# A change to a kernel

A Trainium2 kernel in raw Bass for eight cores. Each change is traced through the code before it is run; then its result is given, and at the end why.

## The inputs

From the reference program:

~~~python
kernel_name = 'mk_decoder_preln_d2_seqx_r8_732a14'
~~~

The reference program's inputs, by name, type and shape, before any split over the cores:

~~~text
x: float32 [8, 256, 128]
ctx_768: float32 [8, 512, 96]
L0_attn_Wqkv: float32 [128, 384]
L0_attn_Wproj: float32 [128, 128]
L0_attn_lambda_q1: float32 [64]
L0_attn_lambda_k1: float32 [64]
L0_attn_lambda_q2: float32 [64]
L0_attn_lambda_k2: float32 [64]
L0_xattn_Wq: float32 [128, 128]
L0_xattn_bq: float32 [128]
L0_xattn_Wk: float32 [96, 128]
L0_xattn_bk: float32 [128]
L0_xattn_Wv: float32 [96, 128]
L0_xattn_bv: float32 [128]
L0_xattn_Wo: float32 [128, 128]
L0_xattn_bo: float32 [128]
L0_ffn_w1: float32 [512, 128]
L0_ffn_b1: float32 [512]
L0_ffn_w2: float32 [128, 512]
L0_ffn_b2: float32 [128]
L1_attn_Wq: float32 [128, 128]
L1_attn_Wk: float32 [128, 128]
L1_attn_Wv: float32 [128, 128]
L1_attn_Wo: float32 [128, 128]
L1_xattn_Wq: float32 [128, 128]
L1_xattn_bq: float32 [128]
L1_xattn_Wk: float32 [96, 128]
L1_xattn_bk: float32 [128]
L1_xattn_Wv: float32 [96, 128]
L1_xattn_bv: float32 [128]
L1_xattn_W1: float32 [128, 256]
L1_xattn_b1: float32 [256]
L1_xattn_W2: float32 [256, 128]
L1_xattn_b2: float32 [128]
L1_ffn_w_gate: int32 [384, 128]
L1_ffn_w_up: int32 [384, 128]
L1_ffn_w_down: int32 [128, 384]
~~~

## The kernel

This version passes the check below. Parts that the changes do not touch are left out, as marked.

~~~python
import math
from contextlib import ExitStack
import numpy as np
import concourse.bass as bass
from concourse import mybir
F32 = mybir.dt.float32
BF16 = mybir.dt.bfloat16
I32 = mybir.dt.int32
ALU = mybir.AluOpType
ACT = mybir.ActivationFunctionType
AX = mybir.AxisListType
NCORES = 8
P = 128
B, S, D = 8, 256, 128
SC, DC = 512, 96
HD = 8
TILES = S // P
LN_EPS = 1e-5
EPS = 1e-6
SCALE = 1.0 / math.sqrt(HD)
LAMBDA_INIT = 0.8 - 0.6 * math.exp(-0.3 * 1)
MASKED = -1e30
NPART = 3
Q_PARTS = (0, 1, 2, 0, 1, 0)
K_PARTS = (0, 1, 0, 1, 0, 2)
Q_RUNS = ((0, 0, 3), (3, 0, 2), (5, 0, 1))
K_RUNS = ((0, 0, 2), (2, 0, 2), (4, 0, 1), (5, 2, 1))
STACK = len(Q_PARTS) * HD
ROWS = STACK + NPART
VW = 32
QH, KVH = 32, 8
# ... lines 32 to 38 left out
WARM = dict(a0=42, c0=8, a1=48, c1=28)
W_A0 = dict(qk=0, v=320, ident=384, proj=512, projp=640, end=768)
COL = dict(c0q=0, c0k=1, c1q=2, c1k=3, f1=4, m1=8)
ROW = dict(c0v=0, c0o=1, f1=2, c1v=3, m2=4)
class Config:
    pass
def attention_config(kind):
# ... lines 46 to 48 left out
    c.key_tiles = SC // P if kind == "cross" else S // P
# ... lines 50 to 108 left out
def build_program(nc):
# ... lines 110 to 112 left out
    ctx_all = dram_in("ctx_all", [B, DC, SC])
# ... lines 114 to 126 left out
    with ctx:
# ... lines 128 to 131 left out
        def sems(prefix, names):
            return {n: sem(f"{prefix}_{n}") for n in names.split()}
        def scratch(name, shape, dt):
            return nc.dram_tensor(name, shape, dt, kind="Internal").ap()
        ps = ctx.enter_context(nc.psum_tensor("ps", [P, 8, 512], F32))
# ... lines 137 to 149 left out
        pair = sb("pair", [P, 2, 2, 4, HD])
        mx = sb("mx", [P, 64])
        m_parts = sb("m_parts", [P, 2, NPART * 16], BF16)
# ... lines 153 to 159 left out
        sq = sb("sq", [P, TILES, D])
# ... lines 161 to 163 left out
        stage = sb("stage", [P, 2 * (B * S * D // P + (B - 1) * SC)], BF16)
        q_stage, k_stage = stage[0:STACK, 0:QH * S], stage[0:STACK, QH * S:(QH + KVH) * S]
        qs, ks_a0 = sb("qs", [P, QH * S], BF16), sb("ks_a0", [P, KVH * S], BF16)
        qc, ks_a1 = sb("qc", [P, 16 * S], BF16), qs[:, 16 * S:32 * S]
        ks_c = sb("ks_c", [P, 16 * SC], BF16)
        q_stack = dict(a0=qs, c0=qc, a1=qs[:, 0:16 * S], c1=qc)
        k_stack = dict(a0=ks_a0, c0=ks_c, a1=ks_a1, c1=ks_c)
        vaug = dict(a0=sb("v_a0", [P, 16, VW]), c0=sb("v_c", [P, 64, VW]), a1=sb("v_a1", [P, 32, VW]))
        vaug["c1"] = vaug["c0"]
        v_nat = sb("v_nat", [P, TILES, 64])
        parts = dict(a0=sb("parts_a0", [P, 3, NPART, S], BF16), ck=sb("parts_ck", [P, 2, NPART, SC], BF16),
                     qk=sb("parts_qk", [P, 2, NPART, S], BF16))
        rest = dict(a0=sb("rest_a0", [P, 3, S]), ck=sb("rest_ck", [P, 2, SC]), qk=sb("rest_qk", [P, 2, S]))
# ... lines 177 to 191 left out
        alpha = sb("alpha", [P, FH1 + D])
        ones = sb("ones", [P, P])
        ctxT = sb("ctxT", [DC, SC])
        NX = B * S * D // P
        chk = stage[:, :].bitcast(F32)
        diag = sq
        both = sb("both", [P, 3])
        bounds = sb("bounds", [P, 5])
        safe = sb("safe", [P, 1], I32)
        o_own, x_gen = (hid[:, i, :].rearrange("p (t d) -> p t d", d=D) for i in range(2))
# ... lines 202 to 210 stand in the diff
        NORM = "own mv sd xn tp xT"
# ... lines 212 to 220 stand in the diff
        KV = " q_in k_in v_in"
        ATT_MAX = " s_mm s_max m_split m_tp m_ev row0 row1 row2 row3"
        late_att = sems("late", ATT + ATT_MAX)
        att = dict(a0=sems("a0", ATT + KV + ATT_MAX + " order order_late o_add"), **{k: late_att | sems(k, KV) for k in ("c0", "a1", "c1")})
        TAIL = "o_tp o_ev mm mm_ev mm2 add"
        tail_a0 = sems("tail_a0", TAIL)
        late_tail = sems("tail", TAIL)
        tail = dict(a0=(tail_a0, 0), c0=(late_tail, 0), a1=(late_tail, 1), c1=(late_tail, 2))
        ffn = sems("ffn", "up act hid out add")
        ffn_base = dict(f1=(0, 0, 0), c1=(4, 4, 1), f2=(6, 6, 2))
        prep = sems("prep", "lam_sum lam_exp abs alpha alpha_ev f1 f2")
        hyp = sems("hyp", "v e")
        flag_of = sems("flag", "gram both mm safe")
        gen = sems("gen", "turn scan x ctx mm h low l k_st k_in verdict v")
        TURN = {what: i + 1 for i, what in enumerate(("scores", "seen", "clip", "exp", "p", "tp", "pT", "av", "o"))}
# ... lines 236 to 240 left out
        cfg = dict(a0=attention_config("causal"), c0=attention_config("cross"),
                   a1=attention_config("hyper"), c1=attention_config("cross"))
        cfg["a0"].before = dict.fromkeys(("steps", "groups", "fills", "units", "maxed"), 0)
        before = dict(cfg["a0"].before)
        for k in ("c0", "a1", "c1"):
# ... lines 246 to 253 left out
        def split_max(eng, op, A, c, u, count):
            n = c.unit_cols
            src, pt, left = mx[:, u * n:(u + 1) * n], m_parts[:, u % 2, 0:NPART * n].rearrange("p (a n) -> p a n", n=n), m_rest[:, u % 2, 0:n]
            op.tensor_copy(pt[:, 0, :], src).then_inc(A["m_split"], 1)
            eng.wait_ge(A["m_split"], 4 * count - 3)
            op.tensor_tensor(left, src, pt[:, 0, :], ALU.subtract).then_inc(A["m_split"], 1)
            eng.wait_ge(A["m_split"], 4 * count - 2)
            op.tensor_copy(pt[:, 1, :], left).then_inc(A["m_split"], 1)
            eng.wait_ge(A["m_split"], 4 * count - 1)
            op.tensor_tensor(pt[:, 2, :], left, pt[:, 1, :], ALU.subtract).then_inc(A["m_split"], 1)
        def reordered(u, v):
# ... lines 265 to 270 stand in the diff
            def keep_warm(b, count):
                for _ in range(count):
                    nc.tensor.matmul(bank(b), identb[:, :], mask_qk[:, :, :].rearrange("p a b -> p (a b)"), start=True, stop=True)
            def norm_pe(k, r=0):
                N, base = norm[k]
                n = base + r
                pe.wait_ge(N["xn"], TILES * (n + 1))
                for j in range(TILES):
                    last = nc.tensor.transpose(bank(7)[:, j * P:(j + 1) * P], xn[:, j, :], ident)
                last.then_inc(N["tp"], 1)
                pe.wait_ge(N["xT"], n + 1)
            def project_a0(r=0):
                J = split_a0
                for i in range(2):
                    nc.tensor.matmul(bank(i)[:, 0:S], wa0[:, i * P:(i + 1) * P], xT[:, :], start=True, stop=True)\
                        .then_inc(J["mm"], 1)
                nc.tensor.matmul(bank(2)[0:64, 0:S], wa0[:, 256:320], xT[:, :], start=True, stop=True).then_inc(J["mm"], 1)
# ... lines 288 to 290 left out
                last.then_inc(J["v_mm"], 1)
            def project_ctx(i, b):
                J = split_ck
                nc.tensor.matmul(bank(b), w_ctx[:, 2 * i * D:(2 * i + 1) * D], ctxT[:, :], start=True, stop=True)\
                    .then_inc(J["mm"], 1)
                for kt in range(SC // P):
                    last = nc.tensor.matmul(bank(b + 1)[:, kt * P:(kt + 1) * P], ctxT[:, kt * P:(kt + 1) * P],
                                            w_ctx[:, (2 * i + 1) * D:(2 * i + 2) * D], start=True, stop=True)
                last.then_inc(J["v_mm"], 1)
            def project_query(k, r=0):
                w = (w_c0 if k == "c0" else w_c1)[:, 0:D]
                J, _ = split_q[k]
                nc.tensor.matmul(bank(0)[:, 0:S], w, xT[:, :], start=True, stop=True).then_inc(J["mm"], 1)
            def score_fill(k, f, n=STACK):
                c = cfg[k]
                o, q, kk = bank(4 + f % 2), q_stack[k][0:n, :], k_stack[k][0:n, :]
                if c.kind == "cross":
                    h, qt = divmod(f, TILES)
                    return nc.tensor.matmul(o, q[:, h * S + qt * P:h * S + (qt + 1) * P], kk[:, h * SC:(h + 1) * SC],
# ... lines 310 to 324 left out
            def scores(k, t):
                c = cfg[k]
                slot, q, kk = ps[:, 2 * (t % 2):2 * (t % 2) + 2, :], q_stack[k][:, :], k_stack[k][:, :]
                if c.kind == "cross":
                    flat = slot.rearrange("p a n -> p (a n)")
                    for kt in range(c.key_tiles):
                        last = nc.tensor.matmul(flat[:, kt * S:(kt + 1) * S], kk[:, t * SC + kt * P:t * SC + (kt + 1) * P],
                                                q[:, t * S:(t + 1) * S], start=True, stop=True)
                    return last
                for j in range(2):
                    h, o = 2 * t + j, slot[:, j, :]
                    qh = q[:, h * S:(h + 1) * S]
                    if c.kind == "hyper":
# ... lines 338 to 340 left out
                        continue
# ... lines 342 to 362 left out
                        else:
                            block_, first = (h // 4) * 2 + kt, (j % 2) * 512
                            rhs = pr[:, first:first + S] if kt == 0 else pr[:, first + S:first + S + P]
                            o = o if kt == 0 else av[32 * j:32 * j + 32, P:S]
                        last = nc.tensor.matmul(o, vaug[k][:, block_, :], rhs, start=(kt == 0), stop=(kt == c.key_tiles - 1),
                                                skip_group_check=True)
                return last
            def attention_pe(k, r=0):
                c, A = cfg[k], att[k]
                f0, t0, g0, u0 = counts(k, r)
                row = [A[f"row{u}"] for u in range(4)] if c.has_max else []
# ... lines 374 to 381 stand in the diff
                        if k == "a0" and i in (6, 12, 18):
                            pe.wait_ge(A["order_late"], 3 * r + i // 6)
                        if i >= 2:
                            pe.wait_ge(A["s_max"], f0 + i - 1)
                        score_fill(k, i, P if r == 0 else STACK).then_inc(A["s_mm"], 1)
                        if i < c.unit_fills + c.lead:
                            keep_warm(6, 1 if k == "a0" else 2 if i >= c.unit_fills else 1)
                    elif what == "max_turn":
                        pe.wait_ge(A["m_split"], 4 * (u0 + i + 1))
                        if max_turned:
                            pe.wait_ge(A["m_ev"], max_turned)
# ... lines 393 to 396 left out
                        nc.tensor.matmul(bank(7)[0:NPART * n, S:S + P], m_parts[:, i % 2, 0:NPART * n], identb[:, :],
                                         start=True, stop=True, skip_group_check=True).then_inc(A["m_tp"], 1)
                    elif what == "step":
                        if c.has_max and i == 0:
                            keep_warm(6, c.warm)
                        if c.has_max and i % c.unit_steps == 0:
                            pe.wait_ge(row[i // c.unit_steps], 16 * (r + 1 + c.before["maxed"]))
# ... lines 404 to 430 left out
            def tail_pe(k, r=0):
                (T, base), A, c = tail[k], att[k], cfg[k]
                n = base + r
# ... lines 434 to 437 left out
                if k == "c1":
                    return
                wt = dict(a0=wa0[:, W_A0["proj"]:W_A0["proj"] + D], c0=w_c0[:, D:2 * D], a1=w_h[:, 3, :])[k]
# ... lines 441 to 443 left out
                last.then_inc(T["mm"], 1)
# ... lines 445 to 461 left out
            def mlp_pe(k, src, w1, w2, tiles):
                for ht in range(tiles):
                    nc.tensor.matmul(bank(ht)[:, 0:S], w1[:, ht * P:(ht + 1) * P], src, start=True, stop=True)\
# ... lines 465 to 473 left out
            def hyper_split_pe():
                J = split_a1
                for i in range(2):
                    nc.tensor.matmul(bank(4 + i)[:, 0:S], w_h[:, i, :], xT[:, :], start=True, stop=True).then_inc(J["mm"], 1)
# ... lines 478 to 480 left out
                last.then_inc(J["v_mm"], 1)
                for i in range(2):
                    pe.wait_ge(J["sq"], i + 1)
                    nc.tensor.matmul(bank(i)[:, 0:S], head_sum, sq_sb[:, i, :], start=True, stop=True).then_inc(J["sum"], 1)
            def alphas_pe():
                pe.wait_ge(prep["abs"], 1)
                pe.wait_ge(ini["ones"], 1)
# ... lines 488 to 492 left out
            def flag_pe():
# ... lines 494 to 497 left out
                sources += [chk[0:DC, NX + i * P:NX + (i + 1) * P] for i in range((B - 1) * SC // P)]
                sources += [ctxT[:, i * P:(i + 1) * P] for i in range(SC // P)]
                sources += [wa0[:, i * P:(i + 1) * P] for i in (0, 1, 2, W_A0["proj"] // P)]
                sources += [w_ctx[:, 0:D], w_c0[:, 0:D]]
                for i, x in enumerate(sources):
# ... lines 503 to 505 left out
            def flag_sums_pe():
                pe.wait_ge(flag_of["both"], 1)
                nc.tensor.matmul(bank(5)[:, 0:3], ones[:, :], both[:, :], start=True, stop=True).then_inc(flag_of["mm"], 1)
            def general_pe():
                c, A = cfg["c0"], att["c0"]
                pe.wait_ge(A["o_nrm"], c.groups)
                for f in range(c.fills):
# ... lines 513 to 521 left out
                    for kt in range(c.key_tiles):
                        last = nc.tensor.matmul(bank(1)[:, 0:HD], pT_gen[:, kt * P:(kt + 1) * P],
                                                vaug["c0"][:, kt * 16 + h, 0:HD], start=(kt == 0), stop=(kt == c.key_tiles - 1))
                    last.then_inc(gen["turn"], 1)
                pe.wait_ge(gen["turn"], turn(c.fills - 1, "o"))
                for kt in range(c.key_tiles):
                    last = nc.tensor.matmul(bank(2)[:, 0:D], ones[:, :], vaug["c0"][:, kt * 16:(kt + 1) * 16, 0:HD],
                                            start=(kt == 0), stop=(kt == c.key_tiles - 1))
                last.then_inc(gen["turn"], 1)
                for r in range(1, B):
                    norm_pe("a0", r)
                    project_a0(r)
                    attention_pe("a0", r)
                    tail_pe("a0", r)
                    norm_pe("c0", r)
# ... lines 537 to 543 stand in the diff
                            pe.wait_ge(gen["scan"], 2 * ((r - 1) * c.fills + f))
                        score_fill("c0", f).then_inc(gen["scan"], 1)
                pe.wait_ge(gen["verdict"], 1)
                nc.tensor.matmul(bank(7)[:, 0:1], ones[:, :], nan_sum[:, :], start=True, stop=True).then_inc(gen["verdict"], 1)
                pe.wait_ge(gen["verdict"], 3)
                pe.wait_ge(gen["ctx"], 16 * B)
            pe.wait_ge(ld["a0"], 16)
            norm_pe("a0")
            project_a0()
            pe.wait_ge(ld["second"], 16 * 5)
            project_ctx(0, 4)
            pe.wait_ge(ini["identb"], 1)
            pe.wait_ge(ini["masks"], 2)
            pe.wait_ge(split_a0["l"], 3)
            keep_warm(0, WARM["a0"])
            pe.wait_ge(split_ck["low"], 2)
            pe.wait_ge(att["c0"]["v_in"], 1)
            pe.wait_ge(ini["rows"], 2)
            pe.wait_ge(ini["zeros"], 2)
# ... lines 563 to 567 left out
            pe.wait_ge(ini["zeros"], 4)
# ... lines 569 to 582 left out
            norm_pe("a1")
            hyper_split_pe()
            pe.wait_ge(att["a1"]["v_in"], 1)
            project_ctx(1, 4)
            keep_warm(6, WARM["a1"])
            pe.wait_ge(split_ck["low"], 4)
            pe.wait_ge(att["c1"]["v_in"], 1)
            attention_pe("a1")
            tail_pe("a1")
            norm_pe("c1")
            project_query("c1")
            keep_warm(6, WARM["c1"])
            attention_pe("c1")
            tail_pe("c1")
            pe.wait_ge(late_tail["o_ev"], 3)
            mlp_pe("c1", oT[:, :], w_c1[:, D:D + FHX], w_c1[:, D + FHX:].rearrange("p (t d) -> p t d", d=D), FHX // P)
# ... lines 599 to 602 left out
        def _(act):
            def norm_act(k, r=0):
                N, base = norm[k]
                n = base + r
                act.wait_ge(N["mv"], TILES * (n + 1))
                nc.scalar.activation(sd[:, :], mv[:, :, 1], ACT.Sqrt, bias=eps_col[:, 0:1]).then_inc(N["sd"], 1)
            def xT_act(k, r=0):
                N, base = norm[k]
                n = base + r
                act.wait_ge(N["tp"], n + 1)
                o, i = xT[:, :], bank(7)[:, 0:S]
                if k == "a0":
                    o, i = o.rearrange("f (p j) -> f j p", j=TILES), i.rearrange("f (j p) -> f j p", j=TILES)
                nc.scalar.activation(o, i, ACT.Copy).then_inc(N["xT"], 1)
            def high_part(J, count, dst, src, bias):
                act.wait_ge(J["mm"], count)
                nc.scalar.activation(dst, src, ACT.Identity, bias=bias).then_inc(J["h"], 1)
# ... lines 620 to 634 stand in the diff
                        ins = nc.scalar.activation(*reordered(u, v), ACT.Copy)
                    ins.then_inc(A["order_late"], 1)
            def causal_values(r=0):
                act.wait_ge(split_a0["v_ev"], r + 1)
                act.dma_start(v_dram.rearrange("(j p) d -> p j d", p=P), v_nat[:, :, :]).then_inc(split_a0["v_st"], 16)
                reorder_late(r)
                act.wait_ge(split_a0["v_st"], 16 * (r + 1))
                for c in range(8):
                    act.dma_start(vaug["a0"][16 * c:16 * c + 16, :, 0:HD],
                                  v_dram.rearrange("(x t) (c d) -> c t x d", t=16, d=HD)[c]).then_inc(att["a0"]["v_in"], 16)
            def hyper_split_act():
                J = split_a1
                for i in range(2):
                    act.wait_ge(J["clip"], i + 1)
                    nc.scalar.activation(sq_sb[:, i, :], clip_sb[:, i, :], ACT.Square).then_inc(J["sq"], 1)
                for i in range(2):
                    act.wait_ge(J["sum"], i + 1)
                    nc.scalar.activation(x0_sb[:, i, :], bank(i)[:, 0:S], ACT.Sqrt, bias=eps_col[:, 1:2]).then_inc(J["x0"], 1)
# ... lines 653 to 658 stand in the diff
                for what, i in act_order(c):
                    if what == "exp":
                        act.wait_ge(A["sc"], t0 + i + 1)
                        if i % c.spg == 0 and i >= c.ring:
                            act.wait_ge(A["av"], g0 + i // c.spg - 1)
                        slot = ps[:, 2 * (i % 2):2 * (i % 2) + 2, :]
                        o = probs[:, i % c.ring, :].rearrange("p (a n) -> p a n", a=2)
                        n = S + P if c.kind == "causal" else 512
                        nc.scalar.activation(o[:, :, 0:n], slot[:, :, 0:n], ACT.Exp, scale=SCALE,
                                             bias=eps_col[:, 2:3] if c.kind == "hyper" else 0.0).then_inc(A["exp"], 1)
                    else:
# ... lines 670 to 674 left out
            def tail_act(k, r=0):
                T, base = tail[k]
                n = base + r
                act.wait_ge(T["o_tp"], n + 1)
                nc.scalar.activation(oT[:, :], bank(0)[:, 0:S], ACT.Copy).then_inc(T["o_ev"], 1)
                if k == "a0":
                    act.wait_ge(T["mm"], n + 1)
# ... lines 682 to 694 left out
            def hyper_in_act():
                for i, (fn, o, s, bias) in enumerate(((ACT.Sqrt, 1, 0, eps_col[:, 1:2]), (ACT.Sqrt, 4, 3, 0.0),
# ... lines 697 to 699 left out
            def hyper_out_act():
                for i, (fn, o, s, bias) in enumerate(((ACT.Sqrt, 2, 1, 0.0), (ACT.Exp, 4, 3, 0.0),
# ... lines 702 to 704 left out
            def general_act():
                for f in range(cfg["c0"].fills):
                    act.wait_ge(gen["turn"], turn(f, "clip"))
# ... lines 708 to 710 left out
                for r in range(1, B):
# ... lines 712 to 720 left out
                    high_part(gen, r, parts["ck"][:, 0, 0, :], bank(4), cols[:, COL["c0k"]:COL["c0k"] + 1])
            act.dma_start(wa0[:, :], in_a0).then_inc(ld["a0"], 16)
            act.wait_ge(ini["eps"], 3)
# ... lines 724 to 730 left out
            for x in (qs[64:P, :], ks_a0[64:P, :], ks_c[64:P, :], qc[64:P, :]):
                x = x.bitcast(F32)
                nc.scalar.activation(x, eps_col[64:P, 0:1].broadcast_to([64, x.shape[1]]), ACT.Copy, scale=0.0).then_inc(ini["zeros"], 1)
            act.wait_ge(ini["values"], 1)
# ... lines 735 to 752 left out
            norm_act("a1")
            hyper_in_act()
            xT_act("a1")
            hyper_split_act()
            split_ctx_act(1, "c1")
            attention_act("a1")
            tail_act("a1")
            hyper_out_act()
            norm_act("c1")
            xT_act("c1")
            split_query_act("c1")
            attention_act("c1")
            tail_act("c1")
            mlp_act("c1", FHX // P, ACT.Relu, COL["m1"])
# ... lines 767 to 770 left out
        def _(dve):
# ... lines 772 to 775 left out
            def norm_dve(k, r=0, x=x_res):
                N, base = norm[k]
                n = base + r
                for j in range(TILES):
                    nc.vector.bn_stats(bn[:, j, :], x[:, j, :]).then_inc(N["own"], 1)
                for j in range(TILES):
                    dve.wait_ge(N["own"], 3 * n + j + 1)
                    nc.vector.bn_aggr(mv[:, j, :], bn[:, j, :]).then_inc(N["mv"], 1)
                dve.wait_ge(N["sd"], n + 1)
                nc.vector.reciprocal(rs[:, :], sd[:, :]).then_inc(N["own"], 1)
                dve.wait_ge(N["own"], 3 * n + 3)
                for j in range(TILES):
                    ins = nc.vector.tensor_scalar(xn[:, j, :], x[:, j, :], mv[:, j, 0:1], rs[:, j:j + 1], ALU.subtract, ALU.mult)
                    if k == "a1":
# ... lines 790 to 792 left out
            def low_parts(J, count, pt, rs_, src, bias):
                dve.wait_ge(J["h"], count)
                if bias is None:
                    ins = nc.vector.tensor_tensor(rs_, src, pt[:, 0, :], ALU.subtract)
                else:
                    ins = nc.vector.scalar_tensor_tensor(rs_, src, bias, pt[:, 0, :], ALU.add, ALU.subtract)
                ins.then_inc(J["low"], 1)
                dve.wait_ge(J["low"], 2 * count - 1)
                nc.vector.tensor_copy(pt[:, 1, :], rs_).then_inc(J["low"], 1)
                dve.wait_ge(J["low"], 2 * count)
                nc.vector.tensor_tensor(pt[:, 2, :], rs_, pt[:, 1, :], ALU.subtract).then_inc(J["l"], 1)
            def split_a0_dve(r=0):
                for i, n in enumerate((P, P, 64)):
                    low_parts(split_a0, 3 * r + i + 1, parts["a0"][0:n, i, :, :], rest["a0"][0:n, i, :], bank(i)[0:n, 0:S], None)
            def split_query_dve(k, r=0):
                i = COL[k + "q"]
                J, base = split_q[k]
                low_parts(J, base + r + 1, parts["qk"][:, 0, :, :], rest["qk"][:, 0, :],
                          bank(0)[:, 0:S], cols[:, i:i + 1])
            def split_ctx_dve(i, k):
                J, col, row = split_ck, COL[k + "k"], ROW[k + "v"]
                low_parts(J, i + 1, parts["ck"][:, i, :, :], rest["ck"][:, i, :], bank(4), cols[:, col:col + 1])
                dve.wait_ge(J["v_mm"], i + 1)
                dve.wait_ge(ini["values"], 2)
                nc.vector.tensor_tensor(
                    vaug[k][:, :, 0:HD].rearrange("p (t h) d -> p t h d", h=16),
                    bank(5).rearrange("p (t h d) -> p t h d", h=16, d=HD),
                    rows[:, row:row + 1, :].rearrange("p o (h d) -> p o h d", d=HD).broadcast_to([P, SC // P, 16, HD]),
# ... lines 821 to 828 stand in the diff
                                      k_stage.rearrange("p (c x t) -> p x c t", c=8, t=16)).then_inc(A["order"], 1)
                for v in range(2):
                    nc.vector.tensor_copy(*reordered(0, v)).then_inc(A["order"], 1)
            def take_max(k, f):
                c = cfg[k]
                src = bank(4 + f % 2)
                if c.kind == "cross":
                    return nc.vector.tensor_reduce(mx[:, f:f + 1], src, AX.X, ALU.max, negate=True)
                g, s = divmod(f, 3)
                ov = mx[:, :].rearrange("p (h v) -> p v h", v=2)
                if s == 0:
                    return nc.vector.tensor_reduce(ov[:, 0, 4 * g:4 * g + 4], src.rearrange("p (h n) -> p h n", h=4),
                                                   AX.X, ALU.max, negate=True)
                h = 4 * g + 2 * (s - 1)
                return nc.vector.tensor_reduce(ov[:, 1, h:h + 2], src.rearrange("p (h n) -> p h n", h=2), AX.X, ALU.max,
                                               negate=True)
            def normalise(k, c, A, g, g0):
# ... lines 846 to 849 left out
                nc.vector.reciprocal(rd, prod[:, :, :, HD]).then_inc(A["o_rd"], 1)
                dve.wait_ge(A["o_rd"], n_rd * (g0 + g) + 1)
                if k == "a0":
# ... lines 853 to 855 left out
                    nc.vector.tensor_tensor(pr, prod[:, :, :, 0:HD], rd.unsqueeze(3).broadcast_to([P, 2, 4, HD]), ALU.mult)\
                        .then_inc(A["o_nrm"], 1)
                    dve.wait_ge(A["o_nrm"], g0 + g + 1)
                    o = o_all[:, :, 2 * HD * g:2 * HD * (g + 1)].rearrange("p v (i d) -> p v i d", d=HD)
                    prv = pr.rearrange("p v (i e) d -> p v e i d", e=2)
                    nc.vector.tensor_tensor(o, prv[:, :, 0], prv[:, :, 1], ALU.add).then_inc(A["o_add"], 1)
                    return
                o = o_all[:, :, 4 * HD * g:4 * HD * (g + 1)].rearrange("p v (j d) -> p v j d", d=HD)
                nc.vector.tensor_tensor(o, prod[:, :, :, 0:HD], rd.unsqueeze(3).broadcast_to([P, 2, 4, HD]), ALU.mult)\
                    .then_inc(A["o_nrm"], 1)
            def attention_dve(k, r=0):
                c, A = cfg[k], att[k]
                f0, _, g0, u0 = counts(k, r)
                for what, i in dve_order(c):
# ... lines 870 to 876 left out
                    elif what == "rows":
                        dve.wait_ge(A["m_tp"], u0 + i + 1)
                        n = c.unit_cols
                        nc.vector.tensor_copy(m_rows[0:NPART * n, i, :], bank(7)[0:NPART * n, S:S + P]).then_inc(A["m_ev"], 1)
                    else:
                        normalise(k, c, A, i, g0)
            def add_rows(row):
                link(nc.vector.tensor_tensor(x_res[:, :, :], x_res[:, :, :], rows[:, row:row + 1, :].broadcast_to([P, TILES, D]),
                                             ALU.add))
            def add_bank(x, src, done, count):
                nc.vector.tensor_tensor(x[:, :, :].rearrange("p t d -> p (t d)"), src,
                                        x[:, :, :].rearrange("p t d -> p (t d)"), ALU.add).then_inc(done, 1)
                dve.wait_ge(done, count)
            def tail_dve(k, r=0, x=x_res):
                T, base = tail[k]
                n = base + r
                dve.wait_ge(T["mm2"] if k == "a0" else T["mm"], n + 1)
                add_bank(x, bank(2 if k == "a0" else 1)[:, 0:S], T["add"], n + 1)
            def ffn_dve(k):
# ... lines 896 to 903 left out
                add_bank(x_res, bank(6)[:, 0:S], ffn["add"], n + 1)
# ... lines 905 to 908 left out
            def space_norms(v):
                link(nc.vector.tensor_tensor(sq[:, :, 1:D], v[:, :, 1:D], v[:, :, 1:D], ALU.mult))
                return nc.vector.tensor_reduce(tok[:, 0, :], sq[:, :, 1:D], AX.X, ALU.add)
            def log_map():
# ... lines 913 to 917 left out
                link(nc.vector.tensor_scalar(T_(3), T_(2), -1.0, None, ALU.add))
                nc.vector.scalar_tensor_tensor(T_(3), T_(2), 1.0, T_(3), ALU.add, ALU.mult).then_inc(hyp["v"], 1)
# ... lines 920 to 924 left out
                nc.vector.tensor_tensor(T_(5), T_(2), T_(4), ALU.add).then_inc(hyp["v"], 1)
                dve.wait_ge(hyp["e"], 4)
                link(nc.vector.tensor_scalar(T_(9), T_(9), EPS, None, ALU.add))
# ... lines 928 to 930 left out
                N, _ = norm["a1"]
                nc.vector.tensor_tensor(xn[:, :, 0], T_(7), T_(10), ALU.mult).then_inc(N["xn"], 1)
                nc.vector.tensor_tensor(sp, sp, per_token(T_(10)), ALU.mult).then_inc(N["xn"], TILES - 1)
            def hyper_split_dve():
                J = split_a1
                for i in range(2):
                    dve.wait_ge(J["mm"], i + 1)
                    nc.vector.tensor_scalar(clip_sb[:, i, :], bank(4 + i)[:, 0:S], -5.0, 5.0, ALU.max, ALU.min).then_inc(J["clip"], 1)
                dve.wait_ge(J["v_mm"], 1)
                dve.wait_ge(ini["values"], 3)
                nc.vector.tensor_copy(vaug["a1"][:, :, 0:HD], bank(6)[:, 0:S].rearrange("p (b d) -> p b d", d=HD))\
                    .then_inc(att["a1"]["v_in"], 1)
                for i in range(2):
                    dve.wait_ge(J["sq"], i + 1)
                    link(nc.vector.tensor_scalar(clip_sb[:, i, :], clip_sb[:, i, :], space_row, None, ALU.mult))
                for i, what in enumerate("qk"):
                    dve.wait_ge(J["x0"], i + 1)
                    nc.vector.scalar_tensor_tensor(f_sb[:, i, :], x0_sb[:, i, :], time_row[what], clip_sb[:, i, :],
                                                   ALU.mult, ALU.add).then_inc(J["f"], 1)
                for i in range(2):
                    dve.wait_ge(J["f"], i + 1)
                    low_parts(J, i + 1, parts["qk"][:, i, :, :], rest["qk"][:, i, :], f_sb[:, i, :], None)
            def exp_map():
                T, base = tail["a1"]
                dve.wait_ge(T["mm"], base + 1)
# ... lines 956 to 959 left out
                nc.vector.tensor_scalar(T_(1), T_(0), 0.0, EPS, ALU.max, ALU.add).then_inc(hyp["v"], 1)
# ... lines 961 to 965 left out
                link(nc.vector.tensor_scalar(T_(7), T_(6), 1.0 / 72, 1.0, ALU.mult, ALU.add))
                for div in (42, 20, 6):
                    link(nc.vector.tensor_tensor(T_(7), T_(7), T_(6), ALU.mult))
                    link(nc.vector.tensor_scalar(T_(7), T_(7), 1.0 / div, 1.0, ALU.mult, ALU.add))
# ... lines 970 to 977 left out
                link(nc.vector.tensor_tensor(T_(9), T_(9), T_(7), ALU.add))
                link(nc.vector.tensor_scalar(T_(10), T_(3), EPS, None, ALU.add))
# ... lines 980 to 984 left out
                link(nc.vector.tensor_tensor(x_res[:, :, 1:D], x_res[:, :, 1:D], sp, ALU.add))
                dve.wait_ge(hyp["e"], 7)
                link(nc.vector.tensor_tensor(x_res[:, :, 0], x_res[:, :, 0], T_(1), ALU.add))
            def causal_values_dve(r=0):
                dve.wait_ge(split_a0["v_mm"], r + 1)
                nc.vector.tensor_copy(v_nat[:, :, :].rearrange("p j d -> p (j d)"), bank(3)[:, 0:P]).then_inc(split_a0["v_ev"], 1)
            def flag_dve():
# ... lines 992 to 994 left out
                link(nc.vector.tensor_reduce(both[:, 0:2], diag[:, :, :], AX.X, ALU.add))
# ... lines 996 to 998 left out
                link(nc.vector.scalar_tensor_tensor(both[:, 1:2], bounds[:, 0:1], 11.0, both[:, 1:2], ALU.mult, ALU.add))
                for v in (bk, coef_):
                    link(nc.vector.scalar_tensor_tensor(bounds[:, 0:1], v, v, bounds[:, 0:1], ALU.mult, ALU.add))
                nc.vector.tensor_tensor(both[:, 0:1], both[:, 0:1], bounds[:, 0:1], ALU.add).then_inc(flag_of["both"], 1)
            def verdict_dve():
                dve.wait_ge(flag_of["mm"], 1)
# ... lines 1005 to 1010 left out
            def general_dve():
# ... lines 1012 to 1015 left out
                def find_nans(i, done, count):
                    dve.wait_ge(done, count)
                    nc.vector.tensor_scalar(s_gen, bank(4 + i % 2), SCALE, None, ALU.mult).then_inc(done, 1)
                    dve.wait_ge(done, count + 1)
# ... lines 1020 to 1022 left out
                for f in range(c.fills):
# ... lines 1024 to 1028 left out
                    step(nc.vector.tensor_reduce(total, p_gen, AX.X, ALU.add))
# ... lines 1030 to 1032 left out
                    nc.vector.tensor_copy(o_own[:, qt, HD * h:HD * (h + 1)], bank(1)[:, 0:HD]).then_inc(gen["turn"], 1)
                dve.wait_ge(gen["turn"], turn(c.fills - 1, "o") + 1)
                step(nc.vector.tensor_scalar(v_mean, bank(2)[:, 0:D], 1.0 / SC, None, ALU.mult))
                for r in range(1, B):
# ... lines 1037 to 1045 left out
                    low_parts(gen, r, parts["ck"][:, 0, :, :], rest["ck"][:, 0, :], bank(4), cols[:, COL["c0k"]:COL["c0k"] + 1])
                    for f in range(c.fills):
                        find_nans(r * c.fills + f, gen["scan"], 2 * ((r - 1) * c.fills + f) + 1)
                nc.vector.tensor_reduce(nan_sum[:, :], nan_cols[:, 0:B * c.fills], AX.X, ALU.add).then_inc(gen["verdict"], 1)
# ... lines 1050 to 1055 left out
            for i, value in enumerate((LN_EPS, 1.0 + EPS, L1_SHIFT)):
                nc.vector.memset(eps_col[:, i:i + 1], value).then_inc(ini["eps"], 1)
# ... lines 1058 to 1064 left out
            nc.vector.tensor_reduce(lam[:, 0:2], lam_v[:, 0], AX.X, ALU.add).then_inc(prep["lam_sum"], 1)
            nc.vector.memset(coef[:, :, :], 1.0 - LAMBDA_INIT)
            dve.wait_ge(ld["const"], 16)
            nc.vector.tensor_copy(mask_kq[:, :], consts[:, 0:P]).then_inc(ini["masks"], 1)
            nc.vector.tensor_copy(mask_qk[:, :, :], consts[:, P:2 * P].unsqueeze(1).broadcast_to([P, 4, P])).then_inc(ini["masks"], 1)
            split_ctx_dve(0, "c0")
            link(nc.vector.tensor_reduce(both[:, 2:3], parts["ck"][:, 0, 0, :], AX.X, ALU.max, apply_absolute_value=True))
# ... lines 1072 to 1074 left out
            link(nc.vector.tensor_scalar(lam[:, 0:1], lam[:, 0:1], LAMBDA_INIT, -(1.0 - LAMBDA_INIT), ALU.add, ALU.mult))
# ... lines 1076 to 1094 left out
            norm_dve("a1")
# ... lines 1096 to 1098 left out
            split_ctx_dve(1, "c1")
            attention_dve("a1")
            exp_map()
            norm_dve("c1")
            split_query_dve("c1")
            attention_dve("c1")
            add_rows(ROW["m2"])
            ffn_dve("c1")
# ... lines 1107 to 1109 left out
        def _(pool):
# ... lines 1111 to 1114 left out
            def signal(ins, done):
                chained[done] = chained.get(done, 0) + 1
                ins.then_inc(ini[done], 1)
                pool.wait_ge(ini[done], chained[done])
            def blank_values(k):
                link(nc.gpsimd.memset(vaug[k][:, :, :], 0.0))
                signal(nc.gpsimd.memset(vaug[k][:, :, HD:HD + 1], 1.0), "values")
            def key_ones(k):
                signal(nc.gpsimd.memset(k_stack[k][32:64, :].bitcast(F32), ONES_BF16), "keys")
            def store_keys(i, k):
                pool.wait_ge(split_ck["l"], i + 1)
                pool.dma_start(parts_k[k].rearrange("s r t -> r s t"), parts["ck"][:, i, :, :]).then_inc(split_ck[f"st{i}"], 16)
                if i:
                    pool.wait_ge(late_tail["add"], i)
                pool.wait_ge(ini["keys"], 2)
                pool.wait_ge(split_ck[f"st{i}"], 16)
                v = parts_k[k].rearrange("s (d h) t -> (s d) h t", d=HD)
                for place, part, count in K_RUNS:
                    pool.dma_start(k_stack[k][HD * place:HD * (place + count), :].rearrange("p (h t) -> p h t", t=SC),
                                   v[HD * part:HD * (part + count)]).then_inc(att[k]["k_in"], 16)
            def split_maxima(k):
                c, A = cfg[k], att[k]
# ... lines 1137 to 1152 left out
            store_keys(0, "c0")
            blank_values("a1")
# ... lines 1155 to 1158 left out
            link(nc.gpsimd.tensor_tensor(t0, t1, t0, ALU.subtract))
            nc.gpsimd.tensor_tensor(t1, f1w[:, :], t0, ALU.mult).then_inc(prep["abs"], 1)
            pool.wait_ge(prep["alpha_ev"], 2)
            link(nc.gpsimd.tensor_tensor(t1[:, 0:FH1], t0[:, 0:FH1], alpha[:, 0:FH1], ALU.mult))
            link(nc.gpsimd.tensor_tensor(t1[:, FH1:2 * FH1].rearrange("p (t d) -> p t d", d=D),
                                         t0[:, FH1:2 * FH1].rearrange("p (t d) -> p t d", d=D),
                                         alpha[:, FH1:FH1 + D].unsqueeze(1).broadcast_to([P, FH1 // P, D]), ALU.mult))
            link(nc.gpsimd.tensor_tensor(t1, t1, f1w[:, :], ALU.subtract))
            nc.gpsimd.tensor_tensor(f1w[:, :], f1w[:, :], t1, ALU.add).then_inc(prep["f1"], 1)
            pool.wait_ge(prep["f1"], 1)
            split_maxima("c0")
# ... lines 1170 to 1182 stand in the diff
                                 v[HD * part:HD * (part + count)]).then_inc(done, 16)
            def stack_a0(r=0):
# ... lines 1185 to 1210 stand in the diff
                    sp.wait_ge(A["m_ev"], counts(k, r)[3] + u + 1)
                    w = c.unit_heads * S
                    sp.dma_start(q_stack[k][STACK:ROWS, u * w:(u + 1) * w], m_rows[0:NPART * c.unit_cols, u, :])\
                        .then_inc(A[f"row{u}"], 16)
            def general_sp():
                sp.wait_ge(split_ck["v_mm"], 1)
                for r in range(1, B):
                    if r >= 2:
                        sp.wait_ge(norm_of["c0"]["xn"], TILES * r)
                        sp.wait_ge(gen["l"], r - 1)
                    sp.dma_start(x_gen, x_all[r].rearrange("(p j) d -> p j d", j=TILES)).then_inc(gen["x"], 16)
                    sp.dma_start(ctxT[:, :], ctx_all[r]).then_inc(gen["ctx"], 16)
                    stack_a0(r)
                    max_rows("a0", r)
                    stack_query("c0", r)
# ... lines 1226 to 1232 stand in the diff
            for dst, src in ((ctxT[:, :], ctx_all[0]), (w_ctx[:, :], in_ctx), (cols[:, :], in_cols),
                             (rows[:, :, :].rearrange("p a d -> p (a d)"), in_rows),
                             (lam_in[:, :, :].rearrange("p a n -> p (a n)"), in_lam)):
                sp.dma_start(dst, src).then_inc(ld["second"], 16)
            stack_a0()
            for dst, src, done in ((w_c0[:, :], in_c0, "weights"), (f1w[:, :], in_f1, "weights"),
                                   (w_h[:, :, :].rearrange("p m d -> p (m d)"), in_h, "weights"), (w_c1[:, :], in_c1, "weights"),
                                   (f2i, in_f2, "weights")):
                sp.dma_start(dst, src).then_inc(ld[done], 16)
            max_rows("a0")
            sp.wait_ge(att["a0"]["order"], 3)
            sp.wait_ge(att["a0"]["order_late"], 3)
            sp.dma_start(chk[:, 0:NX].rearrange("p (b n) -> p b n", b=B), x_all.rearrange("b (p j) d -> p b (j d)", j=TILES))\
                .then_inc(ld["check"], 16)
            sp.dma_start(chk[0:DC, NX:].rearrange("p (b n) -> p b n", n=SC), ctx_all[1:B].rearrange("b c t -> c b t"))\
# ... lines 1248 to 1255 left out
            stack_query("c1")
            max_rows("c1")
            sp.wait_ge(ffn["add"], 3)
# ... lines 1259 to 1268 left out
def lay_out(a):
    def by_d(w):
        return w.reshape(w.shape[0], -1, HD).transpose(0, 2, 1).reshape(w.shape[0], -1)
# ... lines 1272 to 1308 left out
~~~

## The check

Each version is built for the chip and then run in the instruction-level simulator with its race detector on. The run must end, and the outputs must be finite and agree with the reference within bounds. A version can fail by a data race, a semaphore race, a deadlock, NaN or inf, wrong values, a read of memory that it has not written, or a refusal by the build. The simulator fills memory that was never written with NaN and refuses most reads of bytes that still belong to an earlier tile. The race detector takes semaphore waits and drains, with what follows from them, as order. Queue order serves between TensorE's matmuls and transposes, except in the row-tile case below; on another engine it does not order a compute instruction's write after an earlier compute instruction's read, whatever the distance. It also counts as data races, when nothing orders them, two engines on one PSUM bank and 32-partition quadrant, reads included; two matmuls from different row tiles of one tiling mode into one bank and quadrant; and two Pool instructions in which different Q7 cores both read or both write the same 16 partitions, the cores being counted from each operand's start partition. A wait on an engine's compute instruction covers its earlier compute instructions. Most reads of SBUF or PSUM bytes last written under another tensor's name are refused, padding included.

## Change 1, to the kernel above

~~~diff
--- before.py
+++ after.py
@@ -202,9 +202,7 @@
         v_mean, nan_cols = hid[:, 2, 0:D], gate_sb[:, 0, :]
         s_gen, p_gen, pT_gen = probs[:, 4, 0:SC], probs[:, 4, SC:2 * SC], probs[:, 5, 0:SC]
         nan_sum, nan_mask = sb("nan_sum", [P, 1]), sb("nan_mask", [P, 1], I32)
-        parts_q = {k: scratch(f"parts_q_{k}", (NPART, 256 if k == "a0" else P, S), BF16) for k in ("a0", "c0", "a1", "c1")}
-        parts_k = {k: scratch(f"parts_k_{k}", (NPART, 64 if k == "a0" else P, SC if k[0] == "c" else S), BF16)
-                   for k in ("a0", "c0", "a1", "c1")}
+        parts_k = {k: scratch(f"parts_k_{k}", (NPART, P, SC), BF16) for k in ("c0", "c1")}
         v_dram = scratch("v_dram", (S, 64), F32)
         ld = sems("ld", "x a0 const second weights check")
         ini = sems("ini", "eps ones identb masks values keys rows zeros fresh")
@@ -212,9 +210,9 @@
         norm_of = dict(a0=sems("norm_a0", NORM), c0=sems("norm_c0", NORM))
         late_norm = sems("norm", NORM)
         norm = {k: (norm_of[k], 0) for k in norm_of} | {k: (late_norm, i) for i, k in enumerate(("f1", "a1", "c1", "f2"))}
-        split_a0 = sems("split_a0", "mm h low l st v_mm v_ev v_st")
-        split_c0 = sems("split_c0", "mm h low l st")
-        split_a1 = sems("split_a1", "mm clip sq sum x0 f h low l st v_mm")
+        split_a0 = sems("split_a0", "mm h low l v_mm v_ev v_st")
+        split_c0 = sems("split_c0", "mm h low l")
+        split_a1 = sems("split_a1", "mm clip sq sum x0 f h low l v_mm")
         split_q = dict(c0=(split_c0, 0), c1=(split_a1, 2))
         split_ck = sems("split_ck", "mm h low l st0 st1 v_mm")
         ATT = "sc exp av av_ev o_tp o_rd o_nrm"
@@ -265,6 +263,19 @@
             qo = qs[0:STACK, :].rearrange("p (h v c t) -> p v h c t", v=2, c=32, t=4)
             qi = q_stage.rearrange("p (c h v t) -> p v h c t", h=QH, v=2, t=4)
             return qo[:, v, 8 * u:8 * u + 8], qi[:, v, 8 * u:8 * u + 8]
+        def stack_part(queue, dst, i, which, part, done):
+            for slot, own in enumerate(which):
+                if own == part:
+                    queue.dma_start(dst[HD * slot:HD * (slot + 1), :], parts["qk"][:, i, part, :]).then_inc(done, 16)
+        def stage_a0(queue, i, part, A):
+            for slot, own in enumerate(K_PARTS if i == 2 else Q_PARTS):
+                if own != part:
+                    continue
+                if i == 2:
+                    queue.dma_start(k_stage[HD * slot:HD * (slot + 1), :], parts["a0"][0:64, i, part, :]).then_inc(A["k_in"], 16)
+                else:
+                    row = HD * slot + HD // 2 * i
+                    queue.dma_start(q_stage[row:row + HD // 2, :], parts["a0"][:, i, part, :]).then_inc(A["q_in"], 16)
         block = ctx.enter_context(nc.Block())
         @block.tensor
         def _(pe):
@@ -374,8 +385,8 @@
                 if k == "a0":
                     pe.wait_ge(A["order"], 3 * (r + 1))
                 else:
-                    pe.wait_ge(A["q_in"], 16 * len(Q_RUNS) * (r + 1))
-                    pe.wait_ge(A["k_in"], 16 * len(K_RUNS) * (r + 1))
+                    pe.wait_ge(A["q_in"], 16 * len(Q_PARTS) * (r + 1))
+                    pe.wait_ge(A["k_in"], 16 * (len(K_PARTS) if k == "a1" else len(K_RUNS)) * (r + 1))
                 turned, max_turned = g0, u0
                 for what, i, *more in pe_order(c):
                     if what == "fill":
@@ -537,7 +548,7 @@
                     project_query("c0", r)
                     pe.wait_ge(gen["ctx"], 16 * r)
                     nc.tensor.matmul(bank(4), w_ctx[:, 0:D], ctxT[:, :], start=True, stop=True).then_inc(gen["mm"], 1)
-                    pe.wait_ge(A["q_in"], 16 * len(Q_RUNS) * (r + 1))
+                    pe.wait_ge(A["q_in"], 16 * len(Q_PARTS) * (r + 1))
                     pe.wait_ge(gen["k_in"], 16 * len(K_RUNS) * r)
                     for f in range(c.fills):
                         if r > 1 or f:
@@ -620,15 +631,22 @@
             def split_a0_act(r=0):
                 for i, n in enumerate((P, P, 64)):
                     high_part(split_a0, 3 * r + i + 1, parts["a0"][0:n, i, 0, :], bank(i)[0:n, 0:S], 0.0)
+                for i in range(3):
+                    act.wait_ge(split_a0["h"], 3 * r + i + 1)
+                    stage_a0(act, i, 0, att["a0"])
             def split_query_act(k, r=0):
                 i = COL[k + "q"]
                 J, base = split_q[k]
                 high_part(J, base + r + 1, parts["qk"][:, 0, 0, :], bank(0)[:, 0:S], cols[:, i:i + 1])
+                act.wait_ge(J["h"], base + r + 1)
+                if k == "c1":
+                    act.wait_ge(ini["fresh"], 2)
+                stack_part(act, q_stack[k], 0, Q_PARTS, 0, att[k]["q_in"])
             def split_ctx_act(i, k):
                 high_part(split_ck, i + 1, parts["ck"][:, i, 0, :], bank(4), cols[:, COL[k + "k"]:COL[k + "k"] + 1])
             def reorder_late(r):
                 A = att["a0"]
-                act.wait_ge(A["q_in"], 16 * len(Q_RUNS) * (r + 1))
+                act.wait_ge(A["q_in"], 16 * 2 * len(Q_PARTS) * (r + 1))
                 act.wait_ge(ini["rows"], 1)
                 for u in range(1, 4):
                     for v in range(2):
@@ -653,6 +671,10 @@
                 for i in range(2):
                     act.wait_ge(J["f"], i + 1)
                     nc.scalar.activation(parts["qk"][:, i, 0, :], f_sb[:, i, :], ACT.Copy).then_inc(J["h"], 1)
+                act.wait_ge(ini["fresh"], 1)
+                for i, (dst, which, done) in enumerate(((q_stack["a1"], Q_PARTS, "q_in"), (ks_a1, K_PARTS, "k_in"))):
+                    act.wait_ge(J["h"], i + 1)
+                    stack_part(act, dst, i, which, 0, att["a1"][done])
             def attention_act(k, r=0):
                 c, A = cfg[k], att[k]
                 _, t0, g0, _ = counts(k, r)
@@ -821,8 +843,8 @@
                     ALU.add).then_inc(att[k]["v_in"], 1)
             def reorder(r=0):
                 A = att["a0"]
-                dve.wait_ge(A["q_in"], 16 * len(Q_RUNS) * (r + 1))
-                dve.wait_ge(A["k_in"], 16 * len(K_RUNS) * (r + 1))
+                dve.wait_ge(A["q_in"], 16 * 2 * len(Q_PARTS) * (r + 1))
+                dve.wait_ge(A["k_in"], 16 * len(K_PARTS) * (r + 1))
                 dve.wait_ge(ini["keys"], 1)
                 dve.wait_ge(ini["rows"], 1)
                 nc.vector.tensor_copy(ks_a0[0:STACK, :].rearrange("p (x c t) -> p x c t", c=8, t=16),
@@ -1170,13 +1192,14 @@
             nc.gpsimd.tensor_scalar(f2w[:, :, :].rearrange("p a n -> p (a n)"), f2i, WSCALE, None, ALU.mult)\
                 .then_inc(prep["f2"], 1)
             pool.wait_ge(prep["f2"], 1)
-            store_keys(1, "c1")
+            pool.wait_ge(late_tail["add"], 1)
             signal(nc.gpsimd.memset(ks_a1[32:64, :].bitcast(F32), 0.0), "fresh")
             signal(nc.gpsimd.memset(qc[32:64, :].bitcast(F32), 0.0), "fresh")
+            store_keys(1, "c1")
             split_maxima("c1")
         @block.sync
         def _(sp):
-            def runs(k, dst, src, done, which, t):
+            def runs(dst, src, done, which, t):
                 v = src.rearrange("s (d h) t -> (s d) h t", d=HD)
                 for place, part, count in which:
                     sp.dma_start(dst[HD * place:HD * (place + count), :].rearrange("p (h t) -> p h t", t=t),
@@ -1185,26 +1208,20 @@
                 J, A = split_a0, att["a0"]
                 for i in range(3):
                     sp.wait_ge(J["l"], 3 * r + i + 1)
-                    n, dst = (64, parts_k["a0"]) if i == 2 else (P, parts_q["a0"][:, i * P:(i + 1) * P, :])
-                    sp.dma_start(dst.rearrange("s r t -> r s t"), parts["a0"][0:n, i, :, :]).then_inc(J["st"], 16)
-                sp.wait_ge(J["st"], 16 * 3 * (r + 1))
-                runs("a0", q_stage, parts_q["a0"], A["q_in"], Q_RUNS, S)
-                runs("a0", k_stage, parts_k["a0"], A["k_in"], K_RUNS, S)
+                    for part in (1, 2):
+                        stage_a0(sp, i, part, A)
             def stack_query(k, r=0):
                 J, base = split_q[k]
                 sp.wait_ge(J["l"], base + r + 1)
-                sp.dma_start(parts_q[k].rearrange("s r t -> r s t"), parts["qk"][:, 0, :, :]).then_inc(J["st"], 16)
-                sp.wait_ge(J["st"], 16 * (base + r + 1))
-                runs(k, q_stack[k], parts_q[k], att[k]["q_in"], Q_RUNS, S)
+                for part in (1, 2):
+                    stack_part(sp, q_stack[k], 0, Q_PARTS, part, att[k]["q_in"])
             def stack_a1():
                 J, A = split_a1, att["a1"]
-                for i, dst in enumerate((parts_q["a1"], parts_k["a1"])):
+                sp.wait_ge(ini["fresh"], 2)
+                for i, (dst, which, done) in enumerate(((q_stack["a1"], Q_PARTS, "q_in"), (ks_a1, K_PARTS, "k_in"))):
                     sp.wait_ge(J["l"], i + 1)
-                    sp.dma_start(dst.rearrange("s r t -> r s t"), parts["qk"][:, i, :, :]).then_inc(J["st"], 16)
-                sp.wait_ge(J["st"], 32)
-                sp.wait_ge(ini["fresh"], 2)
-                runs("a1", q_stack["a1"], parts_q["a1"], A["q_in"], Q_RUNS, S)
-                runs("a1", ks_a1, parts_k["a1"], A["k_in"], K_RUNS, S)
+                    for part in (1, 2):
+                        stack_part(sp, dst, i, which, part, A[done])
             def max_rows(k, r=0):
                 c, A = cfg[k], att[k]
                 for u in range(c.units):
@@ -1226,7 +1243,7 @@
                     sp.wait_ge(gen["l"], r)
                     sp.dma_start(parts_k["c0"].rearrange("s r t -> r s t"), parts["ck"][:, 0, :, :]).then_inc(gen["k_st"], 16)
                     sp.wait_ge(gen["k_st"], 16 * r)
-                    runs("c0", ks_c, parts_k["c0"], gen["k_in"], K_RUNS, SC)
+                    runs(ks_c, parts_k["c0"], gen["k_in"], K_RUNS, SC)
                 sp.dma_start(ctxT[:, :], ctx_all[0]).then_inc(gen["ctx"], 16)
             sp.dma_start(x_res[:, :, :], x_all[0].rearrange("(p j) d -> p j d", j=TILES)).then_inc(ld["x"], 16)
             sp.dma_start(consts[:, :], in_const).then_inc(ld["const"], 16)
~~~

### Trace

1. Hunks in order.
 - The parts_q scratch and the a0 and a1 parts_k scratches are dropped. parts_k keeps c0 and c1 as (3, 128, 512).
 - The `st` semaphores leave split_a0, split_c0 and split_a1.
 - New helpers `stack_part` and `stage_a0` issue SBUF-to-SBUF DMAs from `parts`.
 - PE waits on q_in and k_in get new totals, in attention and in the general path.
 - ACT issues the part 0 DMAs in split_a0_act, split_query_act and hyper_split_act. reorder_late gets a new total.
 - DVE reorder gets new totals.
 - Pool waits on `late_tail["add"]` and does both `fresh` memsets before store_keys(1).
 - SP issues parts 1 and 2 directly. `runs` loses its argument `k`.

2. Addressing of `stack_part`. The old path took "s (d h) t -> (s d) h t" with d=8, so row d*16+h landed on partition 8*place+d at column h*256+t. The new destination is [8, 4096] and the source `parts["qk"][:, i, part, :]` is [128, 256]. Both hold 32768 elements. Source row p, column t is flat p*256+t, so it lands on row p//16, column (p%16)*256+t. That is the same place. Slot 3 (part 0) gives rows 24 to 31, and old run (3, 0, 2) put part 0 at place 3. Slots 0 to 5 of Q_PARTS reproduce (0,0,3), (3,0,2), (5,0,1), and K_PARTS reproduces the last run (5,2,1).

3. Addressing of `stage_a0`. For queries, the old row index over 256 rows was d*32+h, and tile i covered rows 128i to 128i+127, which is d from 4i to 4i+3. The new `row = HD * slot + HD // 2 * i` writes 4 rows of 8192 elements, 32768 in all, from [128, 256]. For i=1, slot 5, that is rows 44 to 47, inside STACK=48. For keys, 64 source rows of 256 fill 8 rows of 2048, and the width of k_stage is 8*256=2048. Exact.

4. Are operands of unlike shapes legal in one DMA? The passing max_rows line moves `m_rows[0:NPART * c.unit_cols, u, :]`, rows of 128, into `q_stack[k][STACK:ROWS, ...]`, three rows of unit_heads*S. That is the same kind of reshape between two SBUF operands. Each side steps partitions in dim 0 only, which is the form the Trainium skill's DMA page requires. Dtype is bf16 on both sides, so an ACT or SP queue is allowed. Counts per engine are tiny.

5. Totals.
 - a0 q_in: i=0 and i=1, six slots each, is 12 DMAs, 192. ACT gives 3+3 (part 0), SP gives 3+3. The waits ask `16 * 2 * len(Q_PARTS)` = 192.
 - a0 k_in: ACT 3, SP 2+1, 96; the wait is 96.
 - c0 and c1 q_in: 3+3, 96. Their k_in stays at 4 DMAs from Pool, 64, and the conditional picks len(K_RUNS).
 - a1 q_in and k_in: 96 each, and the conditional picks len(K_PARTS).
 Two queues share each semaphore, but every wait asks for the round's full total, so no partial count can satisfy it. The skill's DMA page warns about two DMAs sharing a semaphore only where a wait stands below the sum in flight. A later round's increments come after PE has passed the earlier round.

6. Does each DMA read its source after the write? ACT waits `split_a0["h"]` at 3r+1 to 3r+3 before part 0. It waits `J["h"]` at base+r+1 for the query: 1 for c0, 3 for c1, since the two hyper activations raise split_a1 h to 2. For a1 it waits h 1 and 2. Parts 1 and 2 are sent after `l`, whose DVE instruction follows the low copy through `J["low"]`. All reads are ordered.

7. Can a source be overwritten while a DMA reads it? parts["qk"][:, 0] serves c0, then a1, then c1. PE attention waits the full q_in before the next user's matmul. ACT's later high_part waits `mm`, and the a1 writes depend on f, which follows PE sums. For a0 in round r, `order` and `order_late` follow q_in, PE waits for both, and project_a0 of the next round comes later on PE. Ordered.

8. Destination hazards for a0 and c0. q_stage and k_stage in round 0 have no earlier user in the printed lines; the check load waits `order` 3 and `order_late` 3. In later rounds ACT waits mm from PE, which follows the flag reads and the previous attention. For c0, qc rows 32 to 47 were blanked by an initial memset under ini rows, whose lines are left out. PE waits `ini["rows"]` 2 before attention, and project_query follows, so `mm` carries that order to ACT's DMA just as it did to SP's.

9. Fresh memsets. ks_a1 is qs[:, 4096:8192]. Its earlier readers are a0's PE matmuls. qc is read by c0's scores. Pool now waits `late_tail["add"]` 1, which is c0's tail addition on DVE, after PE's tail matmul and so after c0 attention. The SP row DMAs into qc rows 48 to 50 were waited on by PE too. Formerly the same wait stood inside store_keys ahead of these memsets, so nothing is lost. Where the general path sits relative to that addition is left out; the same wait already guarded ks_c, which that path also reads.

10. Do a1 and c1 writers follow the memsets? ACT waits fresh 1 for ks_a1, and `signal` makes Pool wait between the two, so value 1 means the ks_a1 memset. SP waits fresh 2 before anything in stack_a1; stack_query("c1") comes later on SP. ACT waits fresh 2 before the qc write of c1. Slot 5 of K_PARTS (rows 40 to 47) and slot 4 (32 to 39) therefore land on top of zeros, and rows 48 to 63 stay zero. qs rows 48 to 63 still hold finite a0 values there, multiplied by zero keys.

11. Deadlock: ACT now stops inside hyper_split_act for fresh 1, before split_ctx_act(1). Had fresh stayed after store_keys(1), which waits `split_ck["l"]` 2, that would be a cycle. The moved order removes it: fresh needs split_maxima("c0"), prep f2 and add 1, all of which precede a1 on ACT. Then store_keys(1) gets l 2 after ACT goes on. In split_a0_act, ACT's own h waits refer to instructions already issued, and reorder_late's 192 needs SP, which needs DVE's l, which needs only h.

12. Names: the printed users of parts_k are c0 and c1 only; `runs(ks_c, parts_k["c0"], ...)` matches its new signature; no printed wait on a removed `st` remains. gen k_st and split_ck st0, st1 stay. Space only shrinks, in DRAM.

13. Weighing: addressing, totals and orders all close, and no fault remains. The riskiest new access is ACT's early part 0 write into ks_a1 and qc, closed by `act.wait_ge(ini["fresh"], 1)` and the later 2, together with the memsets moved ahead of store_keys. The forecast is a pass, with residual doubt in the left-out general path.

Verdict before the run: it passes the check (chance of passing: 87 in 100).

### Result

The version passed the check. It also gave the right result on a Trainium2 chip.

## Why change 1 passed

A near version failed with a data race:

~~~text
RaceCondition: Single-core race (core 0)
WRITE(qs) without proper synchronization with prior op WRITE(qs) which is Pool instruction #48, but this WRITE is only synchronized with Pool instructions through #46. The current op is SDMA packets on HWDGE queue of SP (qSPDynamicHW) engines 0,1,2,3,4,5,6,7 (#39 on engine 0).
Prior Instruction I-11139 :  PL Memset wait:S[tail_add]>=1 out=[dt.float32@qs_set+133120:[[4096, 32], [1, 2048]]] mode=Const constant=0  update:S[ini_fresh]++1
[cut]
~~~

From that version to this one:

~~~diff
--- before.py
+++ after.py
@@ -1218,4 +1218,5 @@
             def stack_a1():
                 J, A = split_a1, att["a1"]
+                sp.wait_ge(ini["fresh"], 2)
                 for i, (dst, which, done) in enumerate(((q_stack["a1"], Q_PARTS, "q_in"), (ks_a1, K_PARTS, "k_in"))):
                     sp.wait_ge(J["l"], i + 1)
~~~

The change moves the a1 key rows straight from `parts["qk"]` into `ks_a1`, a view of `qs`, while Pool blanks `ks_a1[32:64, :]`. K_PARTS slot 5 is part 2, so SP's `stack_part` writes rows 40 to 47, inside that memset.

The only other wait in `stack_a1` is `sp.wait_ge(J["l"], i + 1)`. That `l` descends from ACT's `h`, and ACT raises `h` before its own `fresh` wait, so `l` carries no order after Pool's memset. `sp.wait_ge(ini["fresh"], 2)` alone supplies it.

The near version differs by that line. Its message names the memset updating `S[ini_fresh]`, at 133120 = 32 × 4096 + 2048 fp32, which is partition 32 at the start of `ks_a1`. It also names an SP write to `qs` on engines 0 to 7, synchronized with Pool only through #46 while the memset is #48. The message does not give the destination rows; an eight-row slot 5 write is the likely pair, since part 1 lands on rows 8 to 15 and 24 to 31.

A late memset would zero a key part (not run). The value 2 also covers `qc` for `stack_query("c1")`, whose part 1 slot 4 lands on rows 32 to 39 (not run). The message reports the missing synchronization; that a semaphore wait or a drain counts as order is stated in the check.

The trace in hindsight. The forecast was right. Step 10 decided it: "SP waits fresh 2 before anything in stack_a1" is exactly the line missing from the near version. Step 13 gave the top risk to ACT's part 0 write; the run shows the SP write needs its own wait too.

Step 11 goes too far in "all of which precede a1 on ACT": Pool increments `prep["f2"]`, and no printed wait puts it before the start of ACT's a1 work. The needed fact is only that neither it nor `late_tail["add"]` 1, which DVE increments, waits for ACT's a1 work; its cycle argument about `store_keys(1, "c1")` holds.

The recounted totals of 192 and 96 stand. Steps 8 and 9 rested partly on left-out lines, for the `ini["rows"]` memset and the general path's place; the pass shows no fault there in the checked run, but does not show those lines.

To carry over. When DMAs from several queues replace a staged copy into a buffer that another engine blanks, check each queue for its own wait on the blanking, and check that its data semaphore does not merely seem to imply it.
